# A change to a kernel

A Trainium2 kernel in raw Bass. Each change is traced through the code before it is run; then its result is given, and at the end why.

## The inputs

The reference program's inputs, by name, type and shape:

~~~text
x: float32 [4, 256, 128]
ctx_1024: float32 [4, 256, 128]
mask_1x1xSxS2_ik0: int32 [1, 1, 256, 256]
mask_BxS2_bk0: bool [4, 256]
L0_xattn_w_q: float32 [128, 128]
L0_xattn_b_q: float32 [128]
L0_xattn_w_k: float32 [128, 128]
L0_xattn_b_k: float32 [128]
L0_xattn_w_v: float32 [128, 128]
L0_xattn_b_v: float32 [128]
L0_xattn_w_o: float32 [128, 128]
L0_xattn_b_o: float32 [128]
L0_ffn_classifier_weight: float32 [40, 128]
L0_ffn_e_score_correction_bias: float32 [40]
L0_ffn_gate_up_proj: float32 [40, 128, 128]
L0_ffn_down_proj: float32 [32, 128, 64]
L1_xattn_Wq: float32 [128, 128]
L1_xattn_bq: float32 [128]
L1_xattn_Wk: float32 [128, 128]
L1_xattn_bk: float32 [128]
L1_xattn_Wo: float32 [128, 128]
L1_xattn_bo: float32 [128]
L1_ffn_scale: float32 [128]
L1_ffn_centroids: float32 [8, 128]
L1_ffn_up_w: float32 [8, 128, 512]
L1_ffn_down_w: float32 [8, 256, 128]
~~~

## The kernel

This version passes the check below. Parts that the changes do not touch are left out, as marked.

~~~python
import math
from contextlib import ExitStack
import numpy as np
import concourse.bass as bass
from concourse import mybir
F32 = mybir.dt.float32
F32R = mybir.dt.float32r
BF16 = mybir.dt.bfloat16
I32 = mybir.dt.int32
U8 = mybir.dt.uint8
ALU = mybir.AluOpType
ACT = mybir.ActivationFunctionType
AX = mybir.AxisListType
P = 128
B, S, D = 4, 256, 128
T = B * S
TILES = T // P
QT = S // P
H0, DK = 16, 8
PAIRS = H0 // 2
QUADS = H0 // 4
VW = DK + 1
E_ROUTED, E_ZERO, TOP_K, ROUTE_SCALE = 32, 8, 6, 2.5
E_ALL = E_ROUTED + E_ZERO
E1 = 8
UNITS = 16
CHUNK = UNITS * P
GROUPS, GT = 2, 512
MASKED = -float(2 ** 30)
NEG = -3.0e38
TAKEN = 3.0e38
LN_EPS, RMS_EPS = 1e-5, 1e-6
LAG = 3
A_SLOTS = B * PAIRS
B_START = PAIRS + LAG
SLOTS = A_SLOTS + B_START + 1
DOWN_LAG = 3
N_DENSE = GROUPS * UNITS
HID_ROOMS = 4
SPLITS = 20
HID = CHUNK // E1
BLOCKS = GT // P + E1 - 1
ROW = 264
UP_W, DOWN_W = 2 * HID, 2 * D
EXPERT_W = UP_W + DOWN_W
SM = {}
# ... lines 47 to 52 left out
SMALL = _at
SMALL_QK = SM["wv"][0]
ROW_BV, ROW_BO, ROW_BO1, ROW_EB = 0, D, 2 * D, 3 * D
ROWS = 3 * D + E_ALL
def misc_uses():
    uses = []
    for s in range(SLOTS):
        uses += [t for t in slot_tasks(s) if t[0] in MISC_READER]
    for n in range(2 * N_DENSE + 1):
        uses += [t for t in unit_tasks(n // 2, n % 2) if t[0] in MISC_READER]
    for g in range(GROUPS):
        for at in range(2 * (BLOCKS + 2)):
            uses += [t for t in block_tasks(g, "pe", at) if t[0] in MISC_READER]
    return uses
MISC_READER = {
    "xT": "act", "qproj": "dve", "kproj": "dve", "vproj": "dve", "maxT": "dve", "ctx0": "dve",
    "ctx1": "dve", "ctxT": "act", "oproj": "dve", "xT2": "dve", "logits": "dve", "wT": "dve", "yT": "dve",
    "k1proj": "act", "xT3": "act", "q1": "act", "s1": "act", "s1_": "act", "pT": "act", "pT_": "dve", "pv1": "act",
    "oproj1": "dve", "xT4": "dve", "dist": "dve", "rank": "dve",
    "xb0": "dve", "xb1": "dve", "xb2": "dve",
}
PREP = {"norm0": 8, "kproj": 9, "xT": 9, "qproj": 10, "vproj": 12}
TAIL = {"ctx0": 0, "ctx1": 0, "ctxT": 1, "oproj": 2, "norm": 4, "xT2": 5, "logits": 6, "route": 7, "route1": 8,
        "route2": 9, "wT": 11}
WB_ROOMS = 3
LATE_ROUTE = 3
SECOND = {"yT": 6, "norm2": 8, "xT3": 12, "q1": 14, "s1": 16, "s1_": 16, "pT": 19, "pT_": 19, "pv1": 21, "oproj1": 23,
          "norm3": 25, "skip": 26, "xT4": 28, "dist": 30, "rank": 32}
KEYS_AT = (5, 6)
ENGINES = ("pe", "act", "dve", "pool")
BESIDE_BLOCKS = ({"yT": (0, 0, 0, 0), "norm2": (0, 0, 0, 0), "xT3": (0, 0, 0, 0), "q1": (0, 0, 0, 0), "xb0": (0, 0, 0, 0),
# ... lines 84 to 87 left out
def slot_tasks(s):
    tasks = []
    if s == 0:
        return [("kproj", 0), ("xT", 0), ("qproj", 0), ("kproj", 1), ("xT", 1), ("qproj", 1), ("vproj", 0)]
    if s == PAIRS - 1:
        tasks.append(("vproj", 1))
    for b in range(B):
        for name, at in PREP.items():
            if b > 1 and s == PAIRS * (b - 2) + at:
                tasks.append((name, b))
        if s == PAIRS * (b + 1) - 1:
            tasks.insert(0, ("maxT", b))
        tasks += tail_tasks(s, b)
    return tasks
def tail_tasks(s, b):
    return [(name, b) for name, at in TAIL.items() if s == PAIRS * b + B_START + PAIRS + 1 + at]
def unit_tasks(n, late):
    g, u = n // UNITS, n % UNITS
    if g == 0:
        return [task for b in range(B) for task in tail_tasks(SLOTS + u, b)] if late else []
    place = 2 * (n - UNITS) + late
    return [("k1proj", b) for b in range(GROUPS) if KEYS_AT[b] == place] + [
        (name, 0) for name, at in SECOND.items() if at == place]
def block_tasks(g, engine, at):
    k = ENGINES.index(engine)
    return [(name, g if name.startswith("xb") else 1) for name, when in BESIDE_BLOCKS[g].items() if when[k] == at]
def misc_index(task):
    return misc_uses().index(task)
def misc_reads(task):
    uses = misc_uses()
    k = uses.index(task)
    return sum(1 for t in uses[:k + 1] if MISC_READER[t[0]] == MISC_READER[task[0]])
def build(nc, x, ctx_t, ctx_tok, mask_q, mask_k, pad, small, rows, experts, ident, rope, sort, fill, out):
    with ExitStack() as ctx:
        def sb(name, shape, dt=F32):
            return ctx.enter_context(nc.sbuf_tensor(name, shape, dt))
        def sem(name):
            return ctx.enter_context(nc.semaphore(name))
        psum = ctx.enter_context(nc.psum_tensor("psum", [P, 8, 512], F32))
        row_blocks = [nc.dram_tensor(f"row_blocks{g}", [BLOCKS * P, ROW], F32, kind="Internal").ap() for g in range(GROUPS)]
        route = nc.dram_tensor("route", [E_ROUTED, T], F32, kind="Internal").ap()
        qk_scratch = nc.dram_tensor("qk_scratch", [B, 2, 2, 2, DK * PAIRS, S], F32, kind="Internal").ap()
# ... lines 130 to 152 left out
        ctxT = late[:, 3072:4096]
# ... lines 154 to 184 left out
        cls32 = xnT
        wT = sb("wT", [P, 2, S])
# ... lines 187 to 190 left out
        xs = sb("xs", [P, 2, T], F32R)
        sg = early[:, 0:1024].rearrange("p (n t) -> p n t", n=2)
        h32 = early[:, 1024:2048].rearrange("p (n t) -> p n t", n=2)
        yT = early[:, 2048:2560]
# ... lines 195 to 232 left out
        in_x, in_x1, in_xrest, in_ctx0, in_ctx, in_qkw, in_small, in_ident, in_rope, in_ropek, in_mask, in_rows, in_pad, in_late = (
            sem(n) for n in ("in_x", "in_x1", "in_xrest", "in_ctx0", "in_ctx", "in_qkw", "in_small", "in_ident", "in_rope", "in_ropek",
                             "in_mask", "in_rows", "in_pad", "in_late"))
        ones_rows = sem("ones_rows")
        in_raw = [sem(f"in_raw{i}") for i in range(SPLITS // 2)]
        in_wdown = sem("in_wdown")
        scratch_k = [sem(f"scratch_k{b}") for b in range(B)]
        scratch_q = [sem(f"scratch_q{b}") for b in range(B)]
        stack_in = [sem(f"stack_in{b}") for b in range(B)]
        maxrow_in = [sem(f"maxrow_in{b}") for b in range(B)]
        out_done = sem("out_done")
        route_out = [sem(f"route_out{b}") for b in range(B)]
        wb_in = [sem(f"wb_in{i}") for i in range(WB_ROOMS)]
        in_sort, rows_out, out_rows = (sem(n) for n in ("in_sort", "rows_out", "out_rows"))
        filled = [sem(f"filled{g}") for g in range(GROUPS)]
        blocks_in = [[sem(f"blocks_in{g}{c}") for c in range(2)] for g in range(GROUPS)]
        place_ready, weight_ready, token_ready = (sem(n) for n in ("place_ready", "weight_ready", "token_ready"))
        blk_u, blk_h, blk_y, blk_xhi, blk_silu, blk_hid, blk_hhi, blk_hlo, blk_out = (
            sem(n) for n in ("blk_u", "blk_h", "blk_y", "blk_xhi", "blk_silu", "blk_hid", "blk_hhi", "blk_hlo", "blk_out"))
        dve_self, pool_self = sem("dve_self"), sem("pool_self")
        misc_full, misc_dve, misc_act = sem("misc_full"), sem("misc_dve"), sem("misc_act")
        consts_ready, masks_ready, norm_stats, normed = (sem(n) for n in ("consts_ready", "masks_ready", "norm_stats", "normed"))
        maxes_read = sem("maxes_read")
        hidden_ready, up_read, nm1_ready, dve_consts, qk_ready, x4_ready = (
            sem(n) for n in ("hidden_ready", "up_read", "nm1_ready", "dve_consts", "qk_ready", "x4_ready"))
        csum_done = sem("csum_done")
        rw_ready, skip_normed, rms_ready, shift_ready = (
            sem(n) for n in ("rw_ready", "skip_normed", "rms_ready", "shift_ready"))
        rstd_ready, qks_ready, pool_consts, wsplit, acc4_ready = (
            sem(n) for n in ("rstd_ready", "qks_ready", "pool_consts", "wsplit", "acc4_ready"))
        exps_done, pv_evicted, act_exp_rt, silu_ready, y_evicted, whi_ready, xsq_done, qhi_ready = (
            sem(n) for n in ("exps_done", "pv_evicted", "act_exp_rt", "silu_ready", "y_evicted",
                             "whi_ready", "xsq_done", "qhi_ready"))
        notfull_done, scores_max, scores_exp, pv_done, gates_done, ups_done, y_done = (
            sem(n) for n in ("notfull_done", "scores_max", "scores_exp", "pv_done", "gates_done", "ups_done", "y_done"))
        def gate_bank(n):
            return psum[:, (0, 1, 4)[n % 3], :]
        def small_w(name):
            return sm[:, SM[name][0]:SM[name][1]]
        def misc_bank(task):
            return psum[:, 6 + misc_index(task) % 2, :]
        BANK_PV = 4
        BANK_NOTFULL = 5
        def b_bank(t):
            return 0 if t + B_START >= A_SLOTS and t % 2 == 1 else 2
        def a_bank(s):
            return 2 if s < B_START and s % 2 == 1 else 0
        def ln_index(kind, b):
            return LN_ORDER.index((kind, b))
        block = ctx.enter_context(nc.Block())
        LN_ORDER = [(0, 0), (0, 1)]
# ... lines 284 to 296 left out
        def _(sp):
            def x_batches(lo, hi, signal):
                sp.dma_start(x_in[:, QT * lo:QT * hi, :],
                             x[S * lo:S * hi, :].rearrange("(t p) d -> p t d", p=P)).then_inc(signal, 16)
            x_batches(0, 1, in_x)
            sp.dma_start(id32[:, :], ident).then_inc(in_ident, 16)
            sp.dma_start(sm[:, 0:SMALL_QK], small[:, 0:SMALL_QK]).then_inc(in_qkw, 16)
            sp.dma_start(ctxT[:, 0:S], ctx_t[:, 0:S]).then_inc(in_ctx0, 16)
            sp.dma_start(ropet[:, 2:4, :], rope[:, 2:4, :]).then_inc(in_ropek, 16)
            sp.dma_start(maskq_i[:, 0, :, :], mask_q).then_inc(in_mask, 16)
            sp.dma_start(maskq_i[:, 1, :, :], mask_k).then_inc(in_mask, 16)
            sp.dma_start(ropet[:, 0:2, :], rope[:, 0:2, :]).then_inc(in_rope, 16)
            x_batches(1, 2, in_x1)
            sp.dma_start(ctxT[:, S:T], ctx_t[:, S:T]).then_inc(in_ctx, 16)
            sp.dma_start(sm[:, SMALL_QK:SMALL], small[:, SMALL_QK:SMALL]).then_inc(in_small, 16)
            sp.dma_start(rowb[:, :], rows.to_broadcast([P, ROWS])).then_inc(in_rows, 16)
            def late_loads():
                x_batches(2, B, in_xrest)
                sp.dma_start(pad8, pad.to_broadcast([P, T])).then_inc(in_pad, 16)
                sp.dma_start(ctxk[:, :, :], ctx_tok.rearrange("(t p) d -> p t d", p=P)).then_inc(in_late, 16)
            def stack_batch(b):
                def write(t, written):
                    for r in range(2):
                        sp.dma_start(qk_scratch[b, r, t].rearrange("l c q -> c l q"),
                                     qks[64 * r:64 * (r + 1), b % 2, t, :, :].bitcast(F32)).then_inc(written, 16)
                def rows_of(t, r, first):
                    return stacks[64 * r + first:64 * r + first + 16, t, b % 3, :, :].bitcast(F32).rearrange("c j q -> c (j q)")
                def read_both(t, r, first):
                    src = qk_scratch[b, r, t].rearrange("l (d j) q -> (l d) (j q)", j=PAIRS)
                    sp.dma_start(rows_of(t, r, first), src).then_inc(stack_in[b], 16)
                def read_turned(r):
                    src = qk_scratch[b, r, 0].rearrange("l (d j) q -> l d (j q)", j=PAIRS)
                    for half in range(2):
                        sp.dma_start(rows_of(0, r, 16)[8 * half:8 * (half + 1), :], src[1 - half]).then_inc(stack_in[b], 16)
# ... lines 331 to 339 left out
                read_both(1, 1, 0)
                read_both(1, 1, 16)
                sp.wait_ge(scratch_q[b], 32)
                for r in range(2):
                    read_both(0, r, 0)
                    read_turned(r)
            def maxrow_batch(b):
                sp.wait_ge(misc_dve, misc_reads(("maxT", b)))
                for r in range(2):
                    sp.dma_start(stacks[64 * r + 32:64 * r + 33, 0, b % 3, :, :].bitcast(F32),
                                 maxrow[PAIRS * r:PAIRS * (r + 1), b % 2, :].bitcast(F32)).then_inc(maxrow_in[b], 16)
            def route_batch(b):
                sp.wait_ge(misc_dve, misc_reads(("wT", b)))
                sp.dma_start(route[:, S * b:S * (b + 1)], wT[0:E_ROUTED, b % 2, :]).then_inc(route_out[b], 16)
            for s in range(SLOTS):
                for name, b in slot_tasks(s):
                    if name == "kproj":
                        stack_batch(b)
                        if b == 1:
                            late_loads()
                    if name == "maxT":
                        maxrow_batch(b)
                    if name == "wT":
                        route_batch(b)
            sp.dma_start(sortc[:, :], sort).then_inc(in_sort, 16)
            for n in range(N_DENSE):
                g, u = n // UNITS, n % UNITS
                if u == 0:
                    for b in (2 * g, 2 * g + 1):
                        sp.wait_ge(route_out[b], 16)
                if n >= WB_ROOMS:
                    sp.wait_ge(up_read, n - WB_ROOMS + 1)
# ... lines 372 to 390 left out
            def then(ins):
                own[0] += 1
                ins.then_inc(pool_self, 1)
                pool.wait_ge(pool_self, own[0])
# ... lines 395 to 397 left out
            def ones_beside_keys(buffer):
                for r in range(2):
                    nc.gpsimd.memset(stacks[64 * r + 32:64 * r + 33, 1, buffer, :, :].bitcast(F32), 1.0).then_inc(ones_rows, 1)
                pool.wait_ge(ones_rows, 2 * (buffer + 1))
            ones_beside_keys(0)
            def inv_sqrt(n, at):
                pool.wait_ge(norm_stats, n + 1)
                then(nc.gpsimd.tensor_scalar_add(veps[:, at, :], mv[:, at, :, 1], LN_EPS))
                nc.gpsimd.tensor_tensor(rstd[:, at, :], veps[:, at, :], half[:, 0, :], ALU.pow).then_inc(rstd_ready, 1)
            def inv_sqrt_group(n):
                pool.wait_ge(norm_stats, n + 1)
                then(nc.gpsimd.tensor_scalar_add(veps[:, :, :], mv[:, :, :, 1], LN_EPS))
                nc.gpsimd.tensor_tensor(rstd[:, :, :], veps[:, :, :], half[:, :, :], ALU.pow).then_inc(rstd_ready, 1)
            def rms_factor(b):
                pool.wait_ge(norm_stats, ln_index(3, b) + 1)
                then(nc.gpsimd.tensor_scalar(rms[:, 0, :, :], mv[:, :, :, 1], 1.0 + RMS_EPS, LN_EPS * RMS_EPS, ALU.mult, ALU.add))
                nc.gpsimd.tensor_tensor(rms[:, 1, :, :], rms[:, 0, :, :], half[:, :, :], ALU.pow).then_inc(rms_ready, 1)
            def skip_shift(b):
                pool.wait_ge(rstd_ready, ln_index(3, b) + 1)
                then(nc.gpsimd.tensor_scalar(rms[:, 2, :, :], mv[:, :, :, 0], -1.0, None, ALU.mult))
                nc.gpsimd.tensor_tensor(rms[:, 2, :, :], rms[:, 2, :, :], rstd[:, :, :], ALU.mult).then_inc(shift_ready, 1)
            def split_qk(b, t):
                pool.wait_ge(qhi_ready, 2 * b + 2 - t)
                nc.gpsimd.tensor_tensor(qks[:, b % 2, t, 1, :], qk[:, t, :], qks[:, b % 2, t, 0, :].bitcast(F32),
                                        ALU.subtract).then_inc(qks_ready, 1)
            def split_weights(i):
                c, q = i // 4, i % 4
                pool.wait_ge(whi_ready, i + 1)
                ws = ws0[:, c, :, 512 * q:512 * (q + 1)] if c < 2 else we[:, :, 512 * (i - 8):512 * (i - 7)]
                src = raw[:, (i // 2) % 2, 512 * (q % 2):512 * (q % 2 + 1)]
                nc.gpsimd.tensor_tensor(ws[:, 1, :], src, ws[:, 0, :].bitcast(F32), ALU.subtract).then_inc(wsplit, 1)
# ... lines 429 to 464 left out
            def rows_to_blocks(g):
                pool.wait_ge(filled[g], 16 * BLOCKS)
                pool.wait_ge(acc4_ready, g + 1)
                pool.wait_ge(place_ready, g + 1)
                for t in range(4):
                    nc.gpsimd.indirect_dma_start(row_blocks[g], bass.IndirectOffsetOnAxis(ap=place_i[:, g, t:t + 1], axis=0),
                                                 row_tok[:, t, :], None).then_inc(rows_out, 16)
            def block_out(g, j):
                if j == 0:
                    pool.wait_ge(token_ready, g + 1)
                pool.wait_ge(blk_out, BLOCKS * g + j + 1)
                nc.gpsimd.indirect_dma_start(out, bass.IndirectOffsetOnAxis(ap=token_i[:, g, j:j + 1], axis=0),
                                             row_blk[g][:, j, D:2 * D], None, bounds_check=T - 1,
                                             oob_is_err=False).then_inc(out_rows, 16)
# ... lines 479 to 502 left out
        def _(act):
            def split_weights(i):
# ... lines 505 to 516 left out
                src = raw[:, (i // 2) % 2, 512 * (q % 2):512 * (q % 2 + 1)]
                nc.scalar.copy(ws[:, 0, :], src).then_inc(whi_ready, 1)
            def evict(task, dst, src, bias=None):
                act.wait_ge(misc_full, misc_index(task) + 1)
                if bias is None:
                    nc.scalar.copy(dst, src).then_inc(misc_act, 1)
                else:
                    nc.scalar.activation(dst, src, ACT.Identity, bias=bias).then_inc(misc_act, 1)
            def misc_task(name, b):
                task = (name, b)
                m = misc_bank(task) if name in MISC_READER else None
                if name == "xT":
                    evict(task, xnT[:, b % 2, :], m[:, 0:S])
                elif name in ("qproj", "kproj"):
                    t = int(name == "kproj")
                    act.wait_ge(qk_ready, 2 * b + 2 - t)
                    if b >= 2:
                        act.wait_ge((scratch_k if t else scratch_q)[b - 2], 32)
                    nc.scalar.copy(qks[:, b % 2, t, 0, :], qk[:, t, :]).then_inc(qhi_ready, 1)
                elif name == "ctxT":
                    evict(task, ctxnT[:, b % 2, :], m[:, 0:S])
                elif name == "logits":
                    act.wait_ge(misc_dve, misc_reads(task))
                    for t in range(QT):
                        last = nc.scalar.activation(rt_e[:, t, :], rt_s[:, t, :], ACT.Exp,
                                                    bias=rt_neg[:, t:t + 1], accum_out=rt_sum[:, t:t + 1])
                    last.then_inc(act_exp_rt, 1)
                elif name == "k1proj":
                    evict(task, k1T[b].rearrange("p b k -> p (b k)"), m, small_w("bk1"))
                elif name == "xT3":
                    evict(task, xT3[b][:, :, :].rearrange("p b q -> p (b q)"), m)
                elif name == "q1":
                    evict(task, q1T[b][:, :, :].rearrange("p b q -> p (b q)"), m, small_w("bq1"))
                elif name in ("s1", "s1_"):
                    k = int(name == "s1_")
                    act.wait_ge(nm1_ready, 2 * b + k + 1)
                    for t in range(QT):
                        last = nc.scalar.activation(sm1[b][k][:, t, :], m[:, S * t:S * (t + 1)], ACT.Exp,
                                                    bias=nm1[:, k, t:t + 1], accum_out=sum1[:, k, t:t + 1])
                    last.then_inc(misc_act, 1)
                elif name == "pT":
                    evict(task, pT1[b][0], m.rearrange("p (k q) -> p k q", k=QT))
                elif name == "pv1":
                    evict(task, q1T[b][:, :, :].rearrange("p b q -> p (b q)"), m)
                elif name == "dist":
                    act.wait_ge(shift_ready, b + 1)
# ... lines 563 to 566 left out
                elif name == "xT4":
                    act.wait_ge(misc_dve, misc_reads(task))
                    nc.scalar.activation(xsq[:, :, :], cls32[:, :, :], ACT.Square).then_inc(xsq_done, 1)
                elif name in ("xb0", "xb1", "xb2"):
                    c = int(name[-1])
                    n_cols = P * (min(4 * c + 4, BLOCKS) - 4 * c)
                    act.wait_ge(misc_full, misc_index(task) + 1)
                    if b == 1:
                        act.wait_ge(blk_u, BLOCKS)
                    nc.scalar.activation(xbT[c][:, 0, 0:n_cols], m[:, 0:n_cols], ACT.Identity,
                                         scale=small_w("scale")).then_inc(blk_xhi, 1)
            for s in range(SLOTS):
# ... lines 579 to 586 left out
                if t >= 4 and t % 4 == 0:
# ... lines 588 to 591 left out
                    elif c % 2 == 0:
                        act.wait_ge(misc_full, misc_index(("ctx1", c // 2 - 1)) + 1)
                    nc.scalar.copy(pvT[:, 2 * (c % 2):2 * (c % 2) + 2, :],
                                   psum[:, BANK_PV + c % 2, :].rearrange("p (a q) -> p a q", a=2)).then_inc(pv_evicted, 1)
# ... lines 596 to 605 left out
            for n in range(N_DENSE):
# ... lines 607 to 611 left out
                if n == UNITS + DOWN_LAG - 1:
                    act.wait_ge(y_done, UNITS)
                    nc.scalar.copy(yT[:, :], psum[:, 5, :]).then_inc(y_evicted, 1)
                for late in range(2):
                    for name, b in unit_tasks(n, late):
# ... lines 617 to 619 left out
            act.wait_ge(y_done, N_DENSE)
            act.wait_ge(misc_full, misc_index(("yT", 0)) + 1)
            nc.scalar.copy(yT[:, :], psum[:, 5, :]).then_inc(y_evicted, 1)
            act.wait_ge(hidden_ready, N_DENSE)
            for g in range(GROUPS):
# ... lines 625 to 641 left out
        def _(dve):
            own = [0]
            def then(ins):
                own[0] += 1
                ins.then_inc(dve_self, 1)
                dve.wait_ge(dve_self, own[0])
            def norm_begin(at, src):
                for t in range(QT):
                    last = nc.vector.bn_stats(stats[:, at, t, :], src[:, t, :])
                then(last)
                for t in range(QT):
                    last = nc.vector.bn_aggr(mv[:, at, t, :], stats[:, at, t, :])
                last.then_inc(norm_stats, 1)
            def norm_begin_group(src):
                for t in range(4):
                    last = nc.vector.bn_stats(stats[:, t // 2, t % 2, :], src(t))
                then(last)
                for t in range(4):
                    last = nc.vector.bn_aggr(mv[:, t // 2, t % 2, :], stats[:, t // 2, t % 2, :])
                last.then_inc(norm_stats, 1)
            def norm_end(n, src):
                dve.wait_ge(rstd_ready, n + 1)
                for t in range(QT):
                    last = nc.vector.tensor_scalar(xn[:, n % 2, t, :], src[:, t, :], mv[:, n % 2, t, 0:1],
                                                   rstd[:, n % 2, t:t + 1], ALU.subtract, ALU.mult)
                last.then_inc(normed, 1)
# ... lines 668 to 681 left out
            def masks():
                dve.wait_ge(in_mask, 32)
                then(nc.vector.tensor_scalar(maskb[:, :, :, :], maskq_i[:, :, :, :], 0.0, MASKED, ALU.is_equal, ALU.mult))
                then(nc.vector.tensor_reduce(allmasked[:, :], maskb[:, 0, :, :], AX.X, ALU.max))
                then(nc.vector.tensor_scalar(allmasked[:, :], allmasked[:, :], -1.0, None, ALU.is_gt))
                for t in range(QT):
                    last = nc.vector.tensor_scalar(iddiag[:, t, :], id32[:, :], allmasked[:, t:t + 1], None, ALU.mult)
                last.then_inc(masks_ready, 1)
            def zero_masked():
                for t in range(2):
                    last = nc.vector.tensor_tensor(ropet[:, t, :], ropet[:, t, :], psum[:, BANK_NOTFULL, 0:S], ALU.mult)
                then(last)
            def late_consts():
                dve.wait_ge(in_small, 16)
                nc.vector.tensor_scalar(c2[:, 0, :], small_w("cent"), 2.0, None, ALU.mult)
                nc.vector.scalar_tensor_tensor(c2[:, 1, :], small_w("cent"), -1.0, small_w("cent"), ALU.mult, ALU.mult)
                nc.vector.memset(ones16, 1.0).then_inc(consts_ready, 1)
                dve.wait_ge(in_rows, 16)
                dve.wait_ge(in_pad, 16)
                then(nc.vector.tensor_scalar(padneg[:, :, :], pad8.rearrange("p (b k) -> p b k", b=B), NEG, None,
                                             ALU.mult))
            def misc_task(name, b):
                task = (name, b)
                if name in MISC_READER:
                    m = misc_bank(task)
                    if MISC_READER[name] != "dve" and name not in ("s1", "s1_"):
                        return
                    dve.wait_ge(misc_full, misc_index(task) + 1)
                if name in ("qproj", "kproj"):
                    t, names = (0, ("bq", "bqr")) if name == "qproj" else (1, ("bk", "bkr"))
                    nc.vector.scalar_tensor_tensor(rot[:, b % 2, t, 0, :], m[:, 0:S], small_w(names[0]),
                                                   ropet[:, 2 * t, :], ALU.add, ALU.mult)
                    nc.vector.scalar_tensor_tensor(rot[:, b % 2, t, 1, :], m[:, S:2 * S], small_w(names[1]),
                                                   ropet[:, 2 * t + 1, :], ALU.add,
                                                   ALU.mult).then_inc(misc_dve, 1)
                    dve.wait_ge(misc_dve, misc_reads(task))
                    if b >= 1:
                        dve.wait_ge(qks_ready, 2 * b - t)
# ... lines 720 to 736 left out
                elif name == "maxT":
                    nc.vector.tensor_copy(maxrow[:, b % 2, :], m[0:16, 0:S]).then_inc(misc_dve, 1)
                    dve.wait_ge(misc_dve, misc_reads(task))
                elif name in ("ctx0", "ctx1"):
                    t = 0 if name == "ctx0" else 1
                    v = m.rearrange("p (h c) -> p h c", c=32)
                    then(nc.vector.reciprocal(rden[:, t, :], v[:, :, DK]))
                    nc.vector.tensor_tensor(ctxn[:, b % 2, t, :].rearrange("p (h d) -> p h d", d=DK), v[:, :, 0:DK],
                                            rden[:, t, :].unsqueeze(2).to_broadcast([P, H0, DK]),
                                            ALU.mult).then_inc(misc_dve, 1)
                elif name == "oproj":
                    then(nc.vector.tensor_tensor(x_in[:, 2 * b:2 * b + 2, :], x_in[:, 2 * b:2 * b + 2, :],
                                                 rowb[:, ROW_BO:ROW_BO + D].unsqueeze(1).to_broadcast([P, QT, D]), ALU.add))
                    nc.vector.tensor_tensor(xres[:, b % 2, :, :], x_in[:, 2 * b:2 * b + 2, :],
                                            m[:, 0:QT * D].rearrange("p (t d) -> p t d", t=QT), ALU.add).then_inc(misc_dve, 1)
                    dve.wait_ge(misc_dve, misc_reads(task))
                    norm_begin(ln_index(1, b) % 2, xres[:, b % 2, :, :])
                elif name == "norm":
                    norm_end(ln_index(1, b), xres[:, b % 2, :, :])
                elif name == "xT2":
                    cols = slice(S * b, S * (b + 1))
                    then(nc.vector.tensor_copy(cls32[:, b % 2, :], m[:, 0:S]))
                    then(nc.vector.tensor_copy(xs[:, 0, cols], m[:, 0:S]))
                    nc.vector.tensor_tensor(xs[:, 1, cols], m[:, 0:S], xs[:, 0, cols].bitcast(F32),
                                            ALU.subtract).then_inc(misc_dve, 1)
                elif name == "logits":
                    then(nc.vector.tensor_copy(rt_s[:, :, :], m[:, 0:64 * QT].rearrange("p (t e) -> p t e", t=QT)[:, :, 0:E_ALL]))
                    nc.vector.tensor_reduce(rt_neg[:, :], m[:, 0:64 * QT].rearrange("p (t e) -> p t e", t=QT)[:, :, 0:E_ALL],
                                            AX.X, ALU.max, negate=True).then_inc(misc_dve, 1)
                    dve.wait_ge(misc_dve, misc_reads(task))
                elif name == "route":
                    dve.wait_ge(act_exp_rt, b + 1)
                    then(nc.vector.reciprocal(rt_sum[:, :], rt_sum[:, :]))
                    then(nc.vector.tensor_tensor(rt_s[:, :, :], rt_e[:, :, :],
                                                 rt_sum[:, :].unsqueeze(2).to_broadcast([P, QT, E_ALL]), ALU.mult))
# ... lines 772 to 780 left out
                        last = nc.vector.match_replace(rt_mr[:, t, :], rt_rep[:, t, :], rt_sel[:, t, :], TAKEN)
                    then(last)
                elif name == "route2":
                    n = ln_index(1, b)
                    then(nc.vector.scalar_tensor_tensor(rt_w[:, :, :], rt_mr[:, :, 0:E_ALL], TAKEN, rt_s[:, :, :],
                                                        ALU.is_equal, ALU.mult))
                    nc.vector.tensor_scalar(rt_w[:, :, :], rt_w[:, :, :], ROUTE_SCALE, None, ALU.mult).then_inc(rw_ready, 1)
                    dve.wait_ge(rw_ready, b + 1)
                    then(nc.vector.tensor_reduce(rt_zw[:, :], rt_w[:, :, E_ROUTED:E_ALL], AX.X, ALU.add))
                    for t in range(QT):
                        nc.vector.scalar_tensor_tensor(acc[:, 2 * b + t, :], xn[:, n % 2, t, :], rt_zw[:, t:t + 1],
                                                       xres[:, b % 2, t, :], ALU.mult, ALU.add)
                elif name == "wT":
                    if b >= 2:
                        dve.wait_ge(route_out[b - 2], 16)
                    nc.vector.tensor_copy(wT[0:E_ROUTED, b % 2, :], m[0:E_ROUTED, 0:S]).then_inc(misc_dve, 1)
                elif name == "yT":
                    nc.vector.tensor_tensor(acc[:, 4 * b:4 * b + 4, :], acc[:, 4 * b:4 * b + 4, :],
                                            m.rearrange("p (t d) -> p t d", t=4), ALU.add).then_inc(misc_dve, 1)
                    dve.wait_ge(misc_dve, misc_reads(task))
                    norm_begin_group(lambda t: acc[:, 4 * b + t, :])
                elif name == "norm2":
                    dve.wait_ge(rstd_ready, ln_index(2, b) + 1)
                    for t in range(4):
                        last = nc.vector.tensor_scalar(xn[:, t // 2, t % 2, :], acc[:, 4 * b + t, :],
                                                       mv[:, t // 2, t % 2, 0:1], rstd[:, t // 2, t % 2:t % 2 + 1],
                                                       ALU.subtract, ALU.mult)
                    last.then_inc(normed, 1)
# ... lines 809 to 821 left out
                elif name == "oproj1":
                    dve.wait_ge(misc_act, misc_reads(("pv1", b)))
                    dve.wait_ge(dve_self, own[0])
                    then(nc.vector.reciprocal(sum1[:, :, :], sum1[:, :, :]))
# ... lines 826 to 829 left out
                    last.then_inc(misc_dve, 1)
                    dve.wait_ge(misc_dve, misc_reads(task))
                    norm_begin_group(lambda t: xres[:, t // 2, t % 2, :])
                elif name == "norm3":
# ... lines 834 to 866 left out
                elif name == "rank":
# ... lines 868 to 875 left out
                    nc.vector.scalar_tensor_tensor(so_pos, so_first.unsqueeze(1).to_broadcast([P, 4, E1]), float(P), before,
                                                   ALU.mult, ALU.add).then_inc(misc_dve, 1)
                    dve.wait_ge(misc_dve, misc_reads(task))
                    then(nc.vector.tensor_tensor(so_mine, so_pos, oh16[:, 0:4, :], ALU.mult))
                    nc.vector.tensor_reduce(place_i[:, b, :], so_mine, AX.X, ALU.max).then_inc(place_ready, 1)
# ... lines 881 to 887 left out
            for s in range(SLOTS):
# ... lines 889 to 919 left out
                if s == PAIRS + 2:
                    dve.wait_ge(csum_done, 1)
                    then(nc.vector.tensor_copy(c2[:, 1, :], psum[:, BANK_NOTFULL, 0:E1]))
            for n in range(N_DENSE):
# ... lines 924 to 969 left out
        def _(pe):
            uses = misc_uses()
            def claim(task):
                k = uses.index(task)
                if k >= 2:
                    prev = uses[k - 2]
                    pe.wait_ge(misc_dve if MISC_READER[prev[0]] == "dve" else misc_act, misc_reads(prev))
                return misc_bank(task)
            def mm(o, w, r, start=True, stop=True):
                return nc.tensor.matmul(o, w, r, start=start, stop=stop, skip_group_check=True)
            def split3(o, wh, wl, xh, xl, start, stop):
                mm(o, wh, xh, start, False)
                mm(o, wh, xl, False, False)
                return mm(o, wl, xh, False, stop)
            def misc_task(name, b):
# ... lines 985 to 997 left out
                elif name == "qproj":
                    pe.wait_ge(misc_act, misc_reads(("xT", b)))
                    mm(m[:, 0:S], small_w("wq"), xnT[:, b % 2, :])
                    last = mm(m[:, S:2 * S], small_w("wqr"), xnT[:, b % 2, :])
# ... lines 1002 to 1006 left out
                elif name == "vproj":
                    pe.wait_ge(in_small, 16)
                    for k in range(QT):
                        last = mm(m[:, D * k:D * (k + 1)], ctxT[:, S * b + P * k:S * b + P * (k + 1)], small_w("wv"))
                elif name == "maxT":
                    pe.wait_ge(maxes_read, PAIRS * (b + 1))
                    for t in range(QT):
                        last = nc.tensor.transpose(m[0:16, P * t:P * (t + 1)], negmax[:, b % 2, t, :], id32[:, :])
                elif name in ("ctx0", "ctx1"):
                    t = 0 if name == "ctx0" else 1
                    pe.wait_ge(pv_evicted, 2 * (b + 1))
                    for q in range(QUADS):
                        last = nc.tensor.transpose(m[:, P * q:P * (q + 1)], pvT[:, q, P * t:P * (t + 1)], id32[:, :])
                elif name == "ctxT":
                    pe.wait_ge(misc_dve, misc_reads(("ctx1", b)))
                    for t in range(QT):
                        last = nc.tensor.transpose(m[:, P * t:P * (t + 1)], ctxn[:, b % 2, t, :], id32[:, :])
                elif name == "oproj":
                    pe.wait_ge(misc_act, misc_reads(("ctxT", b)))
                    for t in range(QT):
                        last = mm(m[:, D * t:D * (t + 1)], ctxnT[:, b % 2, P * t:P * (t + 1)], small_w("wo"))
                elif name == "xT2":
                    k = ln_index(1, b)
                    pe.wait_ge(normed, k + 1)
                    for t in range(QT):
                        last = nc.tensor.transpose(m[:, P * t:P * (t + 1)], xn[:, k % 2, t, :], id32[:, :])
                elif name == "logits":
                    pe.wait_ge(misc_dve, misc_reads(("xT2", b)))
                    for t in range(QT):
                        last = mm(m[:, 64 * t:64 * t + E_ALL], cls32[:, b % 2, P * t:P * (t + 1)], small_w("cls"))
                elif name == "wT":
                    pe.wait_ge(rw_ready, b + 1)
                    for t in range(QT):
                        last = nc.tensor.transpose(m[0:E_ROUTED, P * t:P * (t + 1)], rt_w[:, t, 0:E_ROUTED], id32[:, :])
                elif name == "yT":
                    pe.wait_ge(y_evicted, b + 1)
                    for t in range(4):
                        last = nc.tensor.transpose(m[:, P * t:P * (t + 1)], yT[:, P * t:P * (t + 1)], id32[:, :])
                elif name == "xT3":
                    pe.wait_ge(normed, 2 * B + b + 1)
                    for t in range(4):
                        last = nc.tensor.transpose(m[:, P * t:P * (t + 1)], xn[:, t // 2, t % 2, :], id32[:, :])
                elif name == "q1":
                    pe.wait_ge(misc_act, misc_reads(("xT3", b)))
                    last = mm(m, small_w("wq1"), xT3[b][:, :, :].rearrange("p b q -> p (b q)"))
                elif name in ("s1", "s1_"):
                    k = int(name == "s1_")
                    pe.wait_ge(misc_act, misc_reads(("q1", b)))
                    pe.wait_ge(consts_ready, 1)
                    mm(m, ones16, padneg[0:1, 2 * b + k, :].unsqueeze(1).to_broadcast([1, QT, S]), True, False)
                    for t in range(QT):
                        last = mm(m[:, S * t:S * (t + 1)], q1T[b][:, k, P * t:P * (t + 1)], k1T[b][:, k, :], False, t == QT - 1)
                elif name in ("pT", "pT_"):
                    a = int(name == "pT_")
                    pe.wait_ge(misc_act, misc_reads(("s1_" if a else "s1", b)))
                    for k in range(QT):
                        for t in range(QT):
                            last = nc.tensor.transpose(m[:, S * k + P * t:S * k + P * (t + 1)],
                                                       sm1[b][a][:, t, P * k:P * (k + 1)], id32[:, :])
                elif name == "pv1":
                    pe.wait_ge(misc_act, misc_reads(("pT", b)))
                    pe.wait_ge(misc_dve, misc_reads(("pT_", b)))
                    pe.wait_ge(in_late, 16)
                    for a in range(2):
# ... lines 1071 to 1073 left out
                elif name == "oproj1":
                    pe.wait_ge(misc_act, misc_reads(("pv1", b)))
                    for t in range(4):
                        last = mm(m[:, D * t:D * (t + 1)], q1T[b][:, t // 2, P * (t % 2):P * (t % 2 + 1)], small_w("wo1"))
# ... lines 1078 to 1086 left out
                elif name == "rank":
                    pe.wait_ge(misc_dve, misc_reads(("dist", b)))
                    last = mm(m[:, 0:5 * E1], before16[:, :], oh16[:, :, :].rearrange("p t e -> p (t e)"), True, False)
                    for t in range(4):
                        last = mm(m[:, E1 * (t + 1):5 * E1], all16[:, :], oh16[:, t, :].unsqueeze(1).to_broadcast([P, 4 - t, E1]),
                                  False, t == 3)
                elif name == "dist":
                    pe.wait_ge(xsq_done, b + 1)
                    pe.wait_ge(consts_ready, 1)
                    for t in range(4):
# ... lines 1097 to 1099 left out
                        last = mm(o, cls32[:, t // 2, tok], c2[:, 0, :], False, True)
                last.then_inc(misc_full, 1)
            for task in slot_tasks(0):
                misc_task(*task)
# ... lines 1104 to 1109 left out
            for s in range(SLOTS):
# ... lines 1111 to 1149 left out
                if t >= 1 and t % 2 == 0:
# ... lines 1151 to 1153 left out
                    if quad % QUADS == 0:
                        pe.wait_ge(misc_dve, misc_reads(("vproj", pb)))
                    if quad % 2 == 0 and quad >= 4:
                        pe.wait_ge(pv_evicted, quad // 2 - 1)
# ... lines 1158 to 1168 left out
                if s == PAIRS + 2:
                    pe.wait_ge(consts_ready, 1)
                    mm(psum[:, BANK_NOTFULL, 0:E1], ones[:, :], c2[:, 1, :]).then_inc(csum_done, 1)
            def down(n):
                g, u = n // UNITS, n % UNITS
                pe.wait_ge(hidden_ready, n + 1)
                if u == 0 and n > 0:
                    pe.wait_ge(y_evicted, g)
                if n == 0:
                    pe.wait_ge(pv_evicted, 2 * B)
                    pe.wait_ge(in_wdown, 16)
                mm(psum[:, 5, :], wdown[:, P * u:P * (u + 1)], hid[:, n % HID_ROOMS, :], u == 0, u == UNITS - 1).then_inc(y_done, 1)
            for n in range(N_DENSE):
                g, u = n // UNITS, n % UNITS
                toks = slice(GT * g, GT * (g + 1))
                if u == 0:
                    pe.wait_ge(misc_dve, misc_reads(("xT2", 2 * g + 1)))
                    pe.wait_ge(wsplit, 8)
                    if g == 0:
# ... lines 1188 to 1206 left out
            def weights_of(g):
                pe.wait_ge(weight_ready, g + 1)
                return nc.values_load_multi_w_load_instructions(
                    weight_i[0:1, g, :], engines=(mybir.EngineType.PE,), min_val=0, max_val=(E1 - 1) * EXPERT_W,
                    skip_runtime_bounds_check_because="clamped to the last expert where it is stored")[1]
            def block_up(g, j, at):
                n = BLOCKS * g + j
                pe.wait_ge(misc_dve, misc_reads((f"xb{j // 4}", g)))
                if n == 0:
                    pe.wait_ge(hidden_ready, N_DENSE)
# ... lines 1217 to 1224 left out
            def hidden_turned(n):
                pe.wait_ge(blk_hid, n + 1)
                if n >= 2:
                    pe.wait_ge(blk_hlo, n - 1)
                for k in range(2):
                    last = nc.tensor.transpose(psum[:, 2 + n % 2, P * k:P * (k + 1)], h32[:, n % 2, P * k:P * (k + 1)], id32[:, :])
                last.then_inc(blk_h, 1)
            def block_down(n, at):
                pe.wait_ge(blk_hlo, n + 1)
                if n == 0:
                    pe.wait_ge(y_evicted, GROUPS)
                if n >= 2:
                    pe.wait_ge(blk_out, n - 1)
                y = psum[:, 5 - n % 2, :]
                w = we[:, :, UP_W:][:, :, bass.ds(at, DOWN_W)]
                for k in range(2):
                    mm(y[:, 0:2 * D], hbT[:, n % 2, 0, k, :], w[:, :, D * k:D * (k + 1)], k == 0, False)
                    last = mm(y[:, 0:D], hbT[:, n % 2, 1, k, :], w[:, 0, D * k:D * (k + 1)], False, k == 1)
                last.then_inc(blk_y, 1)
# ... lines 1244 to 1263 left out
def rope_tables():
    inv = (1.0 / 10000.0 ** (np.arange(0, DK, 2, dtype=np.float32) / DK)).astype(np.float32)
    f = np.arange(S, dtype=np.float32)[None, :] * np.concatenate([inv, inv])[:, None]
    cos, sin = np.cos(f), np.sin(f)
    sign = np.array([-1.0] * (DK // 2) + [1.0] * (DK // 2), np.float32)[:, None]
    one = np.stack([cos / math.sqrt(DK), sign * sin / math.sqrt(DK), cos, sign * sin], axis=1)
    return np.tile(np.repeat(one, PAIRS, axis=0), (2, 1, 1)).astype(np.float32)
SORT_FULL, SORT_LESS, SORT_BLOCK = P, P + 32, P + 96
SORT_TOKEN = SORT_BLOCK + BLOCKS * E1
SORT_COLS = SORT_TOKEN + 4
def sort_tables():
    m = np.zeros((P, SORT_COLS), np.float32)
    m[:, 0:P] = np.triu(np.ones((P, P)), 1)
    m[:, SORT_FULL:SORT_FULL + 32] = np.tile(P * np.arange(4), E1)
    m[:, SORT_LESS:SORT_LESS + 64] = np.tril(np.ones((E1, E1)), -1).reshape(-1)
    m[:, SORT_BLOCK:SORT_BLOCK + BLOCKS * E1] = np.repeat(np.arange(BLOCKS), E1)
    m[:, SORT_TOKEN:] = P * np.arange(4)[None, :] + np.arange(P)[:, None]
    return m
def kernel(x, ctx_1024, mask_1x1xSxS2_ik0, mask_BxS2_bk0, L0_xattn_w_q, L0_xattn_b_q, L0_xattn_w_k, L0_xattn_b_k,
# ... lines 1283 to 1310 left out
    arrays = {
# ... lines 1312 to 1315 left out
        "sort": sort_tables(), "fill": np.tile(np.where(np.arange(ROW) == 2 * D, 4.0 * T, 0.0).astype(np.float32), (P, 1))}
    arrays = {k: np.ascontiguousarray(v) for k, v in arrays.items()}
    nc = bacc.Bacc("TRN2", target_bir_lowering=False, num_devices=1)
    aps = [nc.dram_tensor(k, v.shape, mybir.dt.from_np(v.dtype), kind="ExternalInput").ap() for k, v in arrays.items()]
    out = nc.dram_tensor("out", (T, D), F32, kind="ExternalOutput").ap()
# ... lines 1321 to 1324 left out
~~~

## The check

Each version is built for the chip and then run in the instruction-level simulator with its race detector on. The run must end, and the outputs must be finite and agree with the reference within bounds. A version can fail by a data race, a semaphore race, a deadlock, NaN or inf, wrong values, a read of memory that it has not written, or a refusal by the build. The simulator fills memory that was never written with NaN and refuses most reads of bytes that still belong to an earlier tile.

## Change 1, to the kernel above

~~~diff
--- before.py
+++ after.py
@@ -66,7 +66,7 @@
     return uses
 MISC_READER = {
     "xT": "act", "qproj": "dve", "kproj": "dve", "vproj": "dve", "maxT": "dve", "ctx0": "dve",
-    "ctx1": "dve", "ctxT": "act", "oproj": "dve", "xT2": "dve", "logits": "dve", "wT": "dve", "yT": "dve",
+    "ctx1": "dve", "ctxT": "act", "oproj": "dve", "xT2": "dve", "logits": "dve", "wT": "act", "yT": "dve",
     "k1proj": "act", "xT3": "act", "q1": "act", "s1": "act", "s1_": "act", "pT": "act", "pT_": "dve", "pv1": "act",
     "oproj1": "dve", "xT4": "dve", "dist": "dve", "rank": "dve",
     "xb0": "dve", "xb1": "dve", "xb2": "dve",
@@ -255,7 +255,7 @@
         maxes_read = sem("maxes_read")
         hidden_ready, up_read, nm1_ready, dve_consts, qk_ready, x4_ready = (
             sem(n) for n in ("hidden_ready", "up_read", "nm1_ready", "dve_consts", "qk_ready", "x4_ready"))
-        csum_done = sem("csum_done")
+        csum_done, cls_ready = sem("csum_done"), sem("cls_ready")
         rw_ready, skip_normed, rms_ready, shift_ready = (
             sem(n) for n in ("rw_ready", "skip_normed", "rms_ready", "shift_ready"))
         rstd_ready, qks_ready, pool_consts, wsplit, acc4_ready = (
@@ -349,7 +349,7 @@
                     sp.dma_start(stacks[64 * r + 32:64 * r + 33, 0, b % 3, :, :].bitcast(F32),
                                  maxrow[PAIRS * r:PAIRS * (r + 1), b % 2, :].bitcast(F32)).then_inc(maxrow_in[b], 16)
             def route_batch(b):
-                sp.wait_ge(misc_dve, misc_reads(("wT", b)))
+                sp.wait_ge(misc_act, misc_reads(("wT", b)))
                 sp.dma_start(route[:, S * b:S * (b + 1)], wT[0:E_ROUTED, b % 2, :]).then_inc(route_out[b], 16)
             for s in range(SLOTS):
                 for name, b in slot_tasks(s):
@@ -535,6 +535,14 @@
                     nc.scalar.copy(qks[:, b % 2, t, 0, :], qk[:, t, :]).then_inc(qhi_ready, 1)
                 elif name == "ctxT":
                     evict(task, ctxnT[:, b % 2, :], m[:, 0:S])
+                elif name == "xT2":
+                    act.wait_ge(misc_full, misc_index(task) + 1)
+                    nc.scalar.copy(xs[:, 0, S * b:S * (b + 1)], m[:, 0:S])
+                    nc.scalar.copy(cls32[:, b % 2, :], m[:, 0:S]).then_inc(cls_ready, 1)
+                elif name == "wT":
+                    if b >= 2:
+                        act.wait_ge(route_out[b - 2], 16)
+                    evict(task, wT[0:E_ROUTED, b % 2, :], m[0:E_ROUTED, 0:S])
                 elif name == "logits":
                     act.wait_ge(misc_dve, misc_reads(task))
                     for t in range(QT):
@@ -755,8 +763,7 @@
                     norm_end(ln_index(1, b), xres[:, b % 2, :, :])
                 elif name == "xT2":
                     cols = slice(S * b, S * (b + 1))
-                    then(nc.vector.tensor_copy(cls32[:, b % 2, :], m[:, 0:S]))
-                    then(nc.vector.tensor_copy(xs[:, 0, cols], m[:, 0:S]))
+                    dve.wait_ge(cls_ready, b + 1)
                     nc.vector.tensor_tensor(xs[:, 1, cols], m[:, 0:S], xs[:, 0, cols].bitcast(F32),
                                             ALU.subtract).then_inc(misc_dve, 1)
                 elif name == "logits":
@@ -790,10 +797,6 @@
                     for t in range(QT):
                         nc.vector.scalar_tensor_tensor(acc[:, 2 * b + t, :], xn[:, n % 2, t, :], rt_zw[:, t:t + 1],
                                                        xres[:, b % 2, t, :], ALU.mult, ALU.add)
-                elif name == "wT":
-                    if b >= 2:
-                        dve.wait_ge(route_out[b - 2], 16)
-                    nc.vector.tensor_copy(wT[0:E_ROUTED, b % 2, :], m[0:E_ROUTED, 0:S]).then_inc(misc_dve, 1)
                 elif name == "yT":
                     nc.vector.tensor_tensor(acc[:, 4 * b:4 * b + 4, :], acc[:, 4 * b:4 * b + 4, :],
                                             m.rearrange("p (t d) -> p t d", t=4), ALU.add).then_inc(misc_dve, 1)
@@ -1031,7 +1034,7 @@
                     for t in range(QT):
                         last = nc.tensor.transpose(m[:, P * t:P * (t + 1)], xn[:, k % 2, t, :], id32[:, :])
                 elif name == "logits":
-                    pe.wait_ge(misc_dve, misc_reads(("xT2", b)))
+                    pe.wait_ge(cls_ready, b + 1)
                     for t in range(QT):
                         last = mm(m[:, 64 * t:64 * t + E_ALL], cls32[:, b % 2, P * t:P * (t + 1)], small_w("cls"))
                 elif name == "wT":
~~~

### Trace

1. The hunks, in order.
   - `MISC_READER["wT"]` goes from dve to act. This shifts every `misc_reads` count on `misc_dve` and `misc_act`, and the claim waits on banks 6/7.
   - New semaphore `cls_ready`.
   - SP `route_batch` waits on `misc_act`.
   - ACT gains "xT2": copies PSUM to `xs[:, 0]` and to `cls32`, the latter incrementing `cls_ready`. ACT also gains "wT": a wait on `route_out[b - 2]`, then `evict` to `wT`.
   - DVE "xT2" loses two copies and two `then`s, and waits on `cls_ready`.
   - DVE "wT" is removed.
   - PE "logits" waits on `cls_ready` instead of `misc_dve`.

2. Slots. A tail task sits at slot 8b + 20 + at, and SLOTS = 32 + 11 + 1 = 44.
   - xT2 is at 25, 33, 41, and 49 (unit 5).
   - logits is at 26, 34, 42, and 50 (unit 6).
   - route2 is at 29, 37, 45, 53.
   - wT is at 31, 39, 47 (unit 3), and 55 (unit 11).
   - ctxT is at 21, 29, 37, and 45 (unit 1).

3. Are the counts consistent after the reader moves? `misc_reads` counts uses with the same reader as the task, so it follows the dict. DVE "wT" returns at `if MISC_READER[name] != "dve" and name not in ("s1", "s1_")` and increments nothing. ACT increments `misc_act` once, through `evict`. ACT "xT2" increments only `cls_ready`, and DVE still gives xT2's one `misc_dve`. In the late part, act-read tasks come as ctxT(3) in unit 1, wT(2) in unit 3, wT(3) in unit 11, then k1proj from unit 18, the same order as `misc_uses` when the ACT loop calls them in place. ACT's task calls at 596 to 605 and 617 to 619 are left out. Every printed wait on wT's count was changed with it.

4. Does `cls_ready` cover the first ACT copy, which has no increment? `nc.scalar.copy(xs[:, 0, ...])` comes just before the copy that increments. The Trainium skill's PSUM page says that the ScalarE queue is strict FIFO and that an engine-attached update fires on completion. The two writes touch different buffers and neither reads the other's output. The printed ACT "logits" loop also signals two activations by the last one alone. The increment therefore stands after both copies, and DVE reads a complete `xs[:, 0, cols]`.

5. Can ACT and DVE collide on xT2's bank? The Trainium skill (PSUM) warns that even two reads by different engines on one bank and quadrant raise a collision. DVE passes `dve.wait_ge(cls_ready, b + 1)` before its subtract, and this needs both ACT reads to be complete. The next owner of the bank waits in `claim` for xT2's `misc_dve`, which DVE gives after that subtract. PE's write thus comes after all three reads. For wT, ACT is the only reader, and the claimant two uses later selects `misc_act` from the same dict.

6. Does `cls32` lose an order? It is `xnT`.
   - The last `xT` writes are at slot 9 (b=2) and slot 17 (b=3), also by ACT.
   - qproj reads them on PE at 10 and 18.
   - ACT's xT2(0) write at 25 waits `misc_full` for xT2(0). PE signals that after qproj, and matmuls complete in program order.
   - xT2(2) overwrites half 0, read by logits(0). Its `misc_full` at 41 lies behind the PE work of slot 26.
   - In the second group the "xT4" readers stand behind the tail work of unit 5: DVE itself waited `cls_ready` up to 4 in "xT2".

7. PE "logits" now starts before the DVE subtract. Does it overwrite xT2's bank? Between slots 25 and 26 no misc use intervenes, so logits has index xT2+1 and the other bank. At 33/34, 41/42 and units 5/6 no other tail task falls between either. Its own bank is protected by `claim`. The operand `cls32` is complete at `cls_ready` b+1, and only ACT increments that semaphore, so the threshold has one meaning.

8. The removed DVE "wT" block also removed a DVE wait on `misc_full`. That wait kept route2(b+1) from rewriting `rt_w` while PE transposed it for wT(b). Is it still ordered? route2(1) is at 37 and wT(0) at 31. Between them DVE runs xT2(1) at 33 and logits(1) at 34, each with `dve.wait_ge(misc_full, misc_index(task) + 1)`. Those indices exceed that of wT(0), and `misc_full` rises in PE order. So wT(0)'s transposes are complete before DVE reaches route2(1). For b=2 and b=3: wT(2) in unit 3, xT2(3) in unit 5, route2(3) in unit 9. The same chain holds.

9. The `wT` buffer has two halves. wT(2) overwrites half 0, which the route DMA of batch 0 reads. ACT takes over `act.wait_ge(route_out[b - 2], 16)`, the full count, so the DMA has finished. SP waits `misc_act` for wT(b) before issuing, which means the ACT copy is complete. `route_batch` for b=2 and 3 is called in left-out SP lines.

10. PE dense work reads `xs`, now written by ACT in part 0. It waits `misc_dve` for xT2(2g+1). That increment follows DVE's wait on `cls_ready`, so ACT's copies are included by the chain ACT, DVE, PE. Batches 0 and 1 serve group 0, and 2 and 3 serve group 1 at n=16, after xT2(3) in unit 5.

11. Is there a cycle? For xT2 in slot 25:
    - DVE waits for ACT, and ACT waits for PE's transposes.
    - PE waits `normed`, which DVE gives in "norm" at slot 24, after Pool's rstd.
    - This does not come back to the DVE subtract.

    For wT, ACT waits for PE, which waits `rw_ready` from route2 two slots before; DVE route2 needs ACT's logits exp from slot 26. In slot 31 maxT(3) stands ahead of wT(0) on PE and needs the DVE maxima, not the new ACT work. In unit 3, wT(2) waits `route_out[0]`, issued in SP's slot loop after wT(0). ACT's own exp and silu waits around these tasks are partly left out; no printed line turns any of them back on the subtract or on wT.

12. Operands: ACT already copies F32 into F32R buffers (`ws[:, 0, :]` in `split_weights`) and reads PSUM elsewhere. The DVE subtract has one PSUM tensor and one SBUF tensor. The high part is still produced by an engine copy into `xs`, and that same stored value is subtracted from the PSUM value to give the remainder, so the split remains exact in form. The two dropped `then`s ordered writes that DVE no longer makes; the `own[0]` count falls with them.

13. Weighing: the riskiest access is DVE's later write of `rt_w` against PE's wT transposes, closed by the `misc_full` waits of xT2(b+1) and logits(b+1). Next is the shared read of xT2's bank, closed by `dve.wait_ge(cls_ready, b + 1)`. What stays open lies in left-out lines: where ACT calls its tasks, and SP's late route calls. The forecast is a pass.

Verdict before the run: it passes the check (chance of passing: 80 in 100).

### Result

The version passed the check. It also gave the right result on a Trainium2 chip.

## Why change 1 passed

A near version failed with a data race:

~~~text
PsumBankConflict: PSUM bank conflict (core 0): DVE READ(psum) and the earlier Activation READ(psum) both use PSUM bank 7, partitions 0-31, and nothing orders them: the earlier instruction is Activation instruction #45 and engine DVE is only synchronized with Activation instructions through #44.
Prior Instruction I-651 : ACT TensorCopy out=[dt.float32@xnT_set:[[512, 128], [1, 256]]] in=[dt.float32@psum_set+3584:[[4096, 128], [1, 256]]]  update:S[cls_ready]++1
[cut]
~~~

From that version to this one:

~~~diff
--- before.py
+++ after.py
@@ -256,5 +256,5 @@
         hidden_ready, up_read, nm1_ready, dve_consts, qk_ready, x4_ready = (
             sem(n) for n in ("hidden_ready", "up_read", "nm1_ready", "dve_consts", "qk_ready", "x4_ready"))
-        csum_done, xthi_ready, cls_ready = (sem(n) for n in ("csum_done", "xthi_ready", "cls_ready"))
+        csum_done, cls_ready = sem("csum_done"), sem("cls_ready")
         rw_ready, skip_normed, rms_ready, shift_ready = (
             sem(n) for n in ("rw_ready", "skip_normed", "rms_ready", "shift_ready"))
@@ -538,5 +538,5 @@
                 elif name == "xT2":
                     act.wait_ge(misc_full, misc_index(task) + 1)
-                    nc.scalar.copy(xs[:, 0, S * b:S * (b + 1)], m[:, 0:S]).then_inc(xthi_ready, 1)
+                    nc.scalar.copy(xs[:, 0, S * b:S * (b + 1)], m[:, 0:S])
                     nc.scalar.copy(cls32[:, b % 2, :], m[:, 0:S]).then_inc(cls_ready, 1)
                 elif name == "wT":
@@ -764,5 +764,5 @@
                 elif name == "xT2":
                     cols = slice(S * b, S * (b + 1))
-                    dve.wait_ge(xthi_ready, b + 1)
+                    dve.wait_ge(cls_ready, b + 1)
                     nc.vector.tensor_tensor(xs[:, 1, cols], m[:, 0:S], xs[:, 0, cols].bitcast(F32),
                                             ALU.subtract).then_inc(misc_dve, 1)
~~~

The easiest place to break is the bank of `("xT2", b)`, which now has two engines reading it: ACT twice, into `xs[:, 0]` and then `cls32`, and DVE once in its subtract. The rule comes from the skill's PSUM page, and the message enforces it: two different engines may not access one bank and quadrant at once, reads against reads included.

The near version raised `xthi_ready` on the first ACT copy, and DVE waited only for that. This covered the data DVE needs from `xs[:, 0, cols]`, but not the second ACT copy, which still reads the bank. The message names that copy: output `xnT_set` (the bytes of `cls32`), `update:S[cls_ready]++1`, Activation instruction #45, while DVE was synchronized only through #44. The unseen DVE instruction is likely the xT2 subtract.

Here the first copy signals nothing and DVE has `dve.wait_ge(cls_ready, b + 1)`. That increment sits on the later copy, so both ACT reads precede the subtract. PE may refill the bank only after xT2's `misc_dve` in `claim`, which the subtract gives. Of xT2's work, PE's logits need only `cls_ready`, and they use the other bank. In the kernel before the change, DVE alone read this bank.

The trace in hindsight. The forecast was right. Step 5 decided it: it named the read-read collision and closed it with the wait on `cls_ready`, which the near run confirms. Step 4 settles the uncounted first copy; its completion is inferred from FIFO order, and the message's "through #44" shows that the checker counts ACT instructions in order. Step 1 overstates one point: moving wT shifts only the `misc_reads` counts from wT(0) onward in the use order, not every count, since `misc_reads` counts uses up to the task; nothing later rests on it. The recount agrees: slots 8b + 20 + at, `SLOTS` 44, and logits directly after xT2 in the use order. Steps 3, 9, 11 and 13 left doubts on unprinted lines: ACT's task calls, SP's late `route_batch` calls and ACT's other waits. The pass settles them for the simulator run; the right chip result supports it there.

To carry over. When a PSUM bank's reads are split between ACT and DVE, check that the second engine waits for the first engine's last read of that bank, not only for the value it consumes.
